# A change to a kernel

A Trainium2 kernel in raw Bass. Each change is traced through the code before it is run; then its result is given, and at the end why.

## The inputs

The reference program's inputs, by name, type and shape:

~~~text
x: float32 [2, 512, 128]
cond_1024: float32 [2, 128]
L0_cond_wi: float32 [128, 128]
L0_cond_ni: float32 [128]
L0_cond_wf: float32 [128, 128]
L0_cond_nf: float32 [128]
L0_cond_wg: float32 [128, 128]
L0_cond_ng: float32 [128]
L0_cond_wo: float32 [128, 128]
L0_cond_no_: float32 [128]
L0_cond_gn: float32 [128]
L0_cond_wm1: float32 [1024, 128]
L0_cond_nm1: float32 [128]
L0_cond_wm2: float32 [128, 512]
L0_cond_nm2: float32 [512]
L0_cond_wa0: float32 [128, 128]
L0_cond_na0: float32 [128]
L0_cond_wa1: float32 [1152, 128]
L0_cond_na1: float32 [128]
L0_cond_wa2: float32 [128, 576]
L0_cond_na2: float32 [576]
L0_cond_wa3: float32 [768, 128]
L0_cond_ba3: float32 [768]
L0_cond_na3: float32 [128]
L0_cond_wr: float32 [768]
L0_cond_wa4: float32 [768, 768]
L0_cond_ba4: float32 [768]
L0_cond_na4: float32 [768]
L1_cond_Wqkv: float32 [128, 384]
L1_cond_Wproj: float32 [128, 128]
L1_cond_bproj: float32 [128]
L1_cond_W1: float32 [128, 512]
L1_cond_b1: float32 [512]
L1_cond_W2: float32 [512, 128]
L1_cond_b2: float32 [128]
L1_cond_g1: float32 [128]
L1_cond_be1: float32 [128]
L1_cond_g2: float32 [128]
L1_cond_be2: float32 [128]
L1_cond_Wada: float32 [128, 768]
L1_cond_bada: float32 [768]
~~~

## The kernel

This version passes the check below. Parts that the changes do not touch are left out, as marked.

~~~python
from contextlib import ExitStack
import numpy as np
import concourse.bass as bass
import concourse.mybir as mybir
FP32 = mybir.dt.float32
BF16 = mybir.dt.bfloat16
ALU = mybir.AluOpType
ACT = mybir.ActivationFunctionType
AX = mybir.AxisListType
P = 128
B = 2
L = 512
D = 128
NT = L // P
H = 16
HD = D // H
MLP = 4 * D
ADA = 576
ADAC = -(-ADA // P)
OUT6 = 6 * D
OC = OUT6 // P
MAGIC = 12582912.0
CLIP = 1e-5
BIG = -1e30
def _spans(*items):
    at, out = 0, {}
    for name, width in items:
        out[name] = (at, at + width)
        at += width
    return out, at
CW, CW_N = _spans(("wa0", D), ("wa1", 2 * ADA), ("wa2", ADAC * D), ("wa3", OUT6))
MW, MW_N = _spans(("wi", D), ("wf", D), ("wg", D), ("wo", D), ("wm1", 2 * MLP), ("wm2", MLP))
LW, LW_N = _spans(("Wada", OUT6), ("Wqkv", 3 * D), ("Wproj", D), ("W1", MLP), ("W2", MLP))
CR, CR_N = _spans(("c", D), ("na0", D), ("na1", D), ("na2", ADAC * P), ("na3", D), ("ba3", OUT6),
                  ("wr", OUT6), ("na4", OUT6), ("sel", 2 * P))
BR, BR_N = _spans(("ni", D), ("nf", D), ("ng", D), ("gn", D), ("no", D), ("nm1", D), ("nm2", MLP),
                  ("ba4", OUT6))
CC, CC_N = _spans(("cT", B), ("g", 2), ("be", 2), ("b1", 4), ("bada", 4))
R1, R1_N = _spans(("bproj", D), ("b2", D), ("bgate", 2 * D))
KC, KC_N = _spans(("ident", P), ("maskQ", P), ("maskK", P))
MAIN = ["wi", "wf", "wg", "wo", "wm1", "wm2"]
WCOL = {n: i for i, n in enumerate(["wa0", "wa1", "wa2", "wa3", "wi", "wf", "wg", "wo", "wm1", "wm2", "wa4"])}
WCOUNT = {"wa0": D * D, "wa1": 2 * ADA * D, "wa2": D * ADA, "wa3": OUT6 * D, "wi": D * D, "wf": D * D,
          "wg": D * D, "wo": D * D, "wm1": 2 * MLP * D, "wm2": D * MLP, "wa4": OUT6 * OUT6}
Q_PART = [0, 0, 1, 1, 0, 2]
K_PART = [0, 1, 0, 1, 2, 0]
SROWS = HD * len(Q_PART)
XROWS = SROWS + 3
HG = 4
NG = H // HG
QK_SCALE = (HD ** -0.5, 1.0)
S_ITEMS = [(0, 0, 4), (1, 0, 2), (1, 2, 2)] + [(2, j, 1) for j in range(HG)] + [(3, j, 1) for j in range(HG)]
N_GROUPS = B * NG
def _rotation():
    order = []
    for n in range(N_GROUPS + 1):
        for i in range(len(S_ITEMS)):
            if n < N_GROUPS:
                order.append((n, i))
            if i == 2 and n >= 1:
                order.append((n - 1, "maxima"))
    return {what: k for k, what in enumerate(order)}
NUMBER = _rotation()
S_BANKS = (4, 5, 7)
E_OLD = {2: 3, 4: 4}
E_NEW = {6: 0, 8: 1, 10: 2}
PV_AT = {5: 0, 7: 1, 9: 2, 10: 3}
SEMAPHORES = ["atT_pe", "atT_ready", "at_pe", "attn_ready", "c_gate", "c_mean", "c_mm", "c_q", "c_root", "c_row",
    "c_scale", "c_ssq", "c_tr", "c_xq", "consts_set", "dq4_pe", "dve_seq", "fT_pe", "fT_ready", "f_ready",
    "g_ready", "gate_pe", "gelu_ready", "h_ready", "hrow_pe", "i_ready", "ld_bcast", "ld_col",
    "ld_const", "ld_l1", "ld_mainw", "ld_rows", "ld_x", "ln_root", "ln_var", "m_mean", "m_mm", "m_q",
    "m_root", "m_ssq", "m_tr", "m_xq", "masks_ready", "mod_pe", "mod_ready", "mx_ready", "niT_pe",
    "ni_ready", "nm_ready", "o_ready", "p_ready", "par_ready", "part0", "part1", "part2",
    "pr_pe", "prod_ready", "pv_pe", "pv_ready", "qk_pe", "rest_ready", "s_pe", "s_used",
    "sg_ready", "silu_c", "st_pe", "stack_init", "stored", "uhT_pe", "uh_ready", "v_pe", "v_ready",
    "w1_pe", "w2_pe", "wm1_pe", "wm2_pe", "wsum_ready", "wtot_pe", "x2_ready", "xh_ready", "xhatT_pe",
    "xhat_ready", "xmT_ready", "y_ready"]
def build(nc, x, cond_w, wa4, cond_rows, main_w, l1_w, bcast_rows, cols, rows1, consts, out):
    with ExitStack() as ctx:
        def allocator(stack):
            return lambda name, shape, dt=FP32: stack.enter_context(nc.sbuf_tensor(name, shape, dt))
        ps = ctx.enter_context(nc.psum_tensor("ps", [P, 8 * 512], FP32))
        def bank(i, n=1):
            return ps[:, i * 512:(i + n) * 512]
        sb = allocator(ctx)
        k_f = sb("k_f", [P, KC_N])
        k_b = sb("k_b", [P, KC_N], BF16)
# ... lines 88 to 98 left out
        scT = sb("scT", [P, B])
        modc = sb("modc", [P, 4, B])
        gcol = sb("gcol", [P, 2, B])
        scol = sb("scol", [P, 2, B])
        wproj_g = sb("wproj_g", [P, B, D])
        bproj_g = sb("bproj_g", [1, B, D])
        w2_g = sb("w2_g", [P, B, MLP])
        b2_g = sb("b2_g", [1, B, D])
        xmT = [sb(f"xmT{b}", [P, L]) for b in range(B)]
        part = [[[sb(f"part{b}{i}{p}", [P, L], BF16) for p in range(3)] for i in range(2)] for b in range(B)]
        rest = [[sb(f"rest{b}{i}", [P, L]) for i in range(2)] for b in range(B)]
        negmax = [sb(f"negmax{i}", [P, NT, HG]) for i in range(2)]
        nmrest = sb("nmrest", [P, NT, HG])
        nmpart = [sb(f"nmpart{i}", [P, NT, 3, HG], BF16) for i in range(2)]
        nmT = [sb(f"nmT{i}", [3 * HG, L], BF16) for i in range(2)]
        pvs = [sb(f"pvs{i}", [P, L]) for i in range(2)]
        rden = [sb(f"rden{i}", [P, NT * HG, 1]) for i in range(2)]
        attn = [sb(f"attn{b}", [P, NT, D]) for b in range(B)]
        main = ExitStack()
        mt = allocator(main)
        mwq = mt("mwq", [P, MW_N], BF16)
        brow = mt("brow", [P, BR_N])
# ... lines 121 to 127 left out
        minv = [mt(f"minv{b}", [P, 3, NT]) for b in range(B)]
        dq = [mt(f"dq{b}", [P, 3, NT]) for b in range(B)]
        junk = mt("junk", [P, 2 * ADA])
        wsum = mt("wsum", [P, 16])
        wmean = mt("wmean", [P, 16])
        winv = mt("winv", [P, 16])
        cond = ExitStack()
        ct = allocator(cond)
        cw = ct("cw", [P, CW_N])
# ... lines 137 to 148 left out
        dq4 = ct("dq4", [P, B])
        cond.close()
        mlp = ExitStack()
        lt = allocator(mlp)
        mx = [lt(f"mx{b}", [P, NT, D]) for b in range(B)]
        u3 = [lt(f"u3{b}", [P, 3, NT, D]) for b in range(B)]
        xq3 = [lt(f"xq3{b}", [P, 3, L], BF16) for b in range(B)]
        fg = [lt(f"fg{b}", [P, 3, NT, D]) for b in range(B)]
        fT = [lt(f"fT{b}", [P, L]) for b in range(B)]
        hT = [lt(f"hT{b}", [P, L]) for b in range(B)]
        orow = [lt(f"orow{b}", [P, NT, D]) for b in range(B)]
        sg = [[lt(f"sg{b}{i}", [P, MLP]) for i in range(2)] for b in range(B)]
        prod = [lt(f"prod{b}", [P, NT, MLP]) for b in range(B)]
        uh = [lt(f"uh{b}", [P, NT, MLP]) for b in range(B)]
        xh = [lt(f"xh{b}", [P, MLP // P, L], BF16) for b in range(B)]
        mlp.close()
        main.close()
        QS = [sb(f"QS{b}", [64, H, L], BF16) for b in range(B)]
        KS = [sb(f"KS{b}", [64, H, L], BF16) for b in range(B)]
        V1 = [sb(f"V1{b}", [P, NT, H, 32]) for b in range(B)]
        PT = [sb(f"PT{i}", [P, 5, 1024]) for i in range(2)]
        hid = [PT[b][:, 0:2, :].rearrange("p a n -> p (a n)") for b in range(B)]
        S = {n: ctx.enter_context(nc.semaphore(n)) for n in SEMAPHORES}
        ld_cw = [ctx.enter_context(nc.semaphore(f"ld_cw{i}")) for i in range(4)]
        q_stacked, k_stacked, nm_stacked = ([ctx.enter_context(nc.semaphore(f"{n}_stacked{i}")) for i in range(2)]
                                            for n in ("q", "k", "nm"))
        ld_w4 = [ctx.enter_context(nc.semaphore(f"ld_w4{i}")) for i in range(2)]
        ident = k_f[:, slice(*KC["ident"])]
        ident_b = k_b[:, slice(*KC["ident"])]
        maskq_b = k_b[:, slice(*KC["maskQ"])]
        maskk_b = k_b[:, slice(*KC["maskK"])]
        def tok(t, n=D):
            return slice(t * n, (t + 1) * n)
        def tiles(b):
            return slice(b * NT, (b + 1) * NT)
        def over_tiles(v):
            return v.unsqueeze(1).to_broadcast([P, NT, v.shape[-1]])
        def brow_of(name):
            return brow[:, slice(*BR[name])]
        def crow_of(name, n=None):
            a, z = CR[name]
            return crow[:, a:z if n is None else a + n]
        def par_of(b, i):
            return over_tiles(par[:, b, i * D:(i + 1) * D])
        def cs_of(k, i, j=1):
            return cs[:, k, i:i + j]
        def mean_of(name, p=P):
            return wmean[0:p, WCOL[name]:WCOL[name] + 1]
        def weights(name, c=None):
            a, z = (CW if name in CW else MW)[name]
            n = {"wa2": D, "wm2": D}.get(name, z - a)
            return (cwq if name in CW else mwq)[:, a + (c or 0) * n:a + (c or 0) * n + n]
        COND = [(D, 1, "na0", "wa0", D, 0), (D, 1, "na1", "wa1", 2 * ADA, 1), (ADA, ADAC, "na2", "wa2", D, 0),
                (D, 1, "na3", "wa3", OUT6, 1), (OUT6, OC, "na4", "wa4", OUT6, 0)]
        RMS = 5
        block = ctx.enter_context(nc.Block())
        @block.sync
        def _(sp):
            sp.dma_start(crow[:, :], cond_rows).then_inc(S["ld_rows"], 16)
            for i, name in enumerate(("wa0", "wa1", "wa2", "wa3")):
                sp.dma_start(cw[:, slice(*CW[name])], cond_w[:, slice(*CW[name])]).then_inc(ld_cw[i], 16)
                if i == 0:
                    sp.dma_start(k_f[:, :], consts).then_inc(S["ld_const"], 16)
                    sp.dma_start(ccol[:, :], cols).then_inc(S["ld_col"], 16)
            sp.dma_start(xs[:, :, :], x.rearrange("p (t d) -> p t d", d=D)).then_inc(S["ld_x"], 16)
            half = OC // 2
            for i in range(2):
                sp.dma_start(w4[:, half * i:half * (i + 1), :],
                             wa4[:, half * i * OUT6:half * (i + 1) * OUT6].rearrange("p (c n) -> p c n", n=OUT6)
                             ).then_inc(ld_w4[i], 16)
            sp.dma_start(mw[:, :], main_w).then_inc(S["ld_mainw"], 16)
            sp.dma_start(brow[:, :], bcast_rows.to_broadcast([P, BR_N])).then_inc(S["ld_bcast"], 16)
            sp.dma_start(row1[:, :], rows1).then_inc(S["ld_l1"], 16)
            sp.dma_start(lw[:, :], l1_w).then_inc(S["ld_l1"], 16)
            for b in range(B):
                sp.wait_ge(S["stack_init"], 2)
                for i, (stack, parts, done) in enumerate(((QS, Q_PART, q_stacked), (KS, K_PART, k_stacked))):
                    for want in range(3):
                        sp.wait_ge((S["part0"], S["part1"], S["part2"])[want], 2 * b + i + 1)
                        for slot in [s for s, p in enumerate(parts) if p == want]:
                            sp.dma_start(stack[b][slot * HD:(slot + 1) * HD, :, :],
                                         part[b][i][want][:, :]
                                         ).then_inc(done[b], 16)
            for n in range(B * NG):
                b, g = divmod(n, NG)
                sp.wait_ge(S["s_used"], NUMBER[n, "maxima"] + 1)
                sp.dma_start(QS[b][SROWS:XROWS, g * HG:(g + 1) * HG, :],
                             nmT[n % 2][:, :]
                             ).then_inc(nm_stacked[n % 2], 16)
            for b in range(B):
                sp.wait_ge(S["y_ready"], b + 1)
                sp.dma_start(out[:, b * NT * D:(b + 1) * NT * D].rearrange("p (t d) -> p t d", d=D),
                             xs[:, tiles(b), :]).then_inc(S["stored"], 16)
            sp.wait_ge(S["stored"], 16 * B)
        @block.gpsimd
        def _(pool):
            nc.gpsimd.memset(ones[:, :], 1.0).then_inc(S["consts_set"], 1)
            nc.gpsimd.memset(mhalf[:, :], -0.5).then_inc(S["consts_set"], 1)
            nc.gpsimd.memset(cu[:, :], 0.0).then_inc(S["consts_set"], 1)
            pool.wait_ge(S["consts_set"], 3)
            def root(r, v):
                return nc.gpsimd.tensor_tensor(r, v, mhalf[0:v.shape[0], 0:v.shape[-1]], ALU.pow)
            for n, k in enumerate((0, 1, 2, 3, RMS, 4)):
                pool.wait_ge(S["c_mean"], n + 1)
                root(cs_of(k, 2), cs_of(k, 1)).then_inc(S["c_root"], 1)
                if n == 1:
                    pool.wait_ge(S["ln_var"], 1)
                    root(rstd[:, :], veps[:, :]).then_inc(S["ln_root"], 1)
            for stage in range(3):
                for b in range(B):
                    pool.wait_ge(S["m_mean"], B * stage + b + 1)
                    root(rms[b][:, stage, :], vms[b][:, stage, :]).then_inc(S["m_root"], 1)
            for b in range(B):
                pool.wait_ge(S["ln_var"], 1 + b + 1)
                root(rstd[:, tiles(b)], veps[:, tiles(b)]).then_inc(S["ln_root"], 1)
            for stage in range(3, 5):
                for b in range(B):
                    pool.wait_ge(S["m_mean"], B * stage + b + 1)
                    root(rms[b][:, stage, :], vms[b][:, stage, :]).then_inc(S["m_root"], 1)
            for b in range(B):
                pool.wait_ge(S["ln_var"], 3 + b + 1)
                root(rstd[:, tiles(b)], veps[:, tiles(b)]).then_inc(S["ln_root"], 1)
            pool.wait_ge(S["x2_ready"], B)
            pool.wait_ge(S["ln_root"], 3 + B)
            for b in range(B):
                nc.gpsimd.memset(KS[b][32:64, :, :], 1.0).then_inc(S["stack_init"], 1)
            pool.wait_ge(S["stack_init"], B)
            for b in range(B):
                nc.gpsimd.memset(V1[b][:, :, :, HD + 1:32], 0.0).then_inc(S["stack_init"], 1)
                nc.gpsimd.memset(V1[b][:, :, :, HD:HD + 1], 1.0).then_inc(S["stack_init"], 1)
            for b in range(B):
                pool.wait_ge(S["ln_var"], 5 + b + 1)
                root(rstd[:, tiles(b)], veps[:, tiles(b)]).then_inc(S["ln_root"], 1)
        @block.scalar
        def _(act):
            def magnitudes(src, name, c=0):
                nc.scalar.activation(junk[:, 0:src.shape[-1]], src, ACT.Abs,
                                     accum_out=wsum[:, WCOL[name] + c:WCOL[name] + c + 1]
                                     ).then_inc(S["wsum_ready"], 1)
# ... lines 288 to 292 left out
            nc.scalar.activation(junk[0:B, 0:D], cy[:, 0:D], ACT.Square, accum_out=cs_of(0, 0)).then_inc(S["c_ssq"], 1)
            for i, name in enumerate(("wa0", "wa1", "wa2", "wa3")):
                act.wait_ge(ld_cw[i], 16)
                act.wait_ge(S["c_ssq"], 1)
# ... lines 297 to 339 left out
            ssqs = [0]
            def squares(src, b, stage, width=D, ts=range(NT)):
                ring = 4 if width == D else 2
                for t in ts:
                    old = ssqs[0] - (ring - 1 if width == D or ssqs[0] > 4 * B * NT else 0)
                    if old > 0:
                        act.wait_ge(S["m_ssq"], old)
                    at = ssqs[0] % ring * width
                    nc.scalar.activation(junk[:, at:at + width], src(t), ACT.Square,
                                         accum_out=ssq[b][:, stage, t:t + 1]).then_inc(S["m_ssq"], 1)
                    ssqs[0] += 1
            def to_columns(dst, src, n):
                act.wait_ge(S["m_tr"], n + 1)
                nc.scalar.activation(dst, src, ACT.Copy, bias=-MAGIC).then_inc(S["m_xq"], 1)
            for b in range(B):
                act.wait_ge(S["mx_ready"], b + 1)
                squares(lambda t: mx[b][:, t, :], b, 0)
            for b in range(B):
                for j in range(3):
                    to_columns(xq3[b][:, j, :], bank(4 * b + j), 3 * b + j)
            def gate(b, j, fn, done):
                act.wait_ge(S["m_mm"], 3 * b + j + 1)
                for t in range(NT):
                    ins = nc.scalar.activation(fg[b][:, j, t, :], bank(4 * b + (3, 0, 1)[j])[:, tok(t)], fn,
                                               scale=dq[b][:, j, t:t + 1])
                ins.then_inc(done, 1)
            for b in range(B):
                gate(b, 1, ACT.Sigmoid, S["f_ready"])
# ... lines 368 to 373 left out
            for b in range(B):
                act.wait_ge(S["hrow_pe"], b + 1)
                squares(lambda t: bank(4 * b)[:, tok(t)], b, 1)
            for b in range(B):
                act.wait_ge(S["o_ready"], b + 1)
                squares(lambda t: orow[b][:, t, :], b, 2)
            for b in range(B):
                to_columns(xq3[b][:, 0, :], bank(4 * b + 1), 6 + b)
            for b in range(B):
                act.wait_ge(S["mx_ready"], B + b + 1)
                squares(lambda t: mx[b][:, t, :], b, 3)
            for b in range(B):
                to_columns(xq3[b][:, 1, :], bank(4 * b + 3), 8 + b)
            for t in range(NT + 1):
                for b in range(B):
                    if t < NT:
                        act.wait_ge(S["wm1_pe"], B * t + b + 1)
                        if t >= 2:
                            act.wait_ge(S["prod_ready"], B * (t - 2) + b + 1)
                        nc.scalar.activation(sg[b][t % 2][:, :], bank(4 * b + 2 * (t % 2)), ACT.Silu,
                                             scale=dq[b][:, 0, t:t + 1]).then_inc(S["sg_ready"], 1)
                    if t >= 1:
                        act.wait_ge(S["prod_ready"], B * (t - 1) + b + 1)
                        squares(lambda t: prod[b][:, t, :], b, 4, MLP, [t - 1])
            for b in range(B):
                act.wait_ge(S["uhT_pe"], b + 1)
                for c in range(MLP // P):
                    nc.scalar.activation(xh[b][:, c, :], bank(4 * b + c), ACT.Copy, bias=-MAGIC
                                         ).then_inc(S["xh_ready"], 1)
            for b in range(B):
                act.wait_ge(S["xhatT_pe"], b + 1)
                act.wait_ge(S["mod_ready"], 1)
                nc.scalar.activation(xmT[b][:, :], bank(4 * b + 1), ACT.Identity, bias=scol[:, 0, b:b + 1],
                                     scale=gcol[:, 0, b:b + 1]).then_inc(S["xmT_ready"], 1)
            for b in range(B):
                for i in range(2):
                    act.wait_ge(S["qk_pe"], 2 * b + i + 1)
                    nc.scalar.activation(part[b][i][0][:, :], bank(4 * b + 2 + i), ACT.Copy,
                                         scale=QK_SCALE[i]).then_inc(S["part0"], 1)
                for i in range(2):
                    act.wait_ge(S["rest_ready"], 2 * b + i + 1)
                    nc.scalar.activation(part[b][i][1][:, :], rest[b][i][:, :], ACT.Copy).then_inc(S["part1"], 1)
                act.wait_ge(S["v_pe"], b + 1)
                act.wait_ge(S["stack_init"], 3 * B)
                nc.scalar.activation(V1[b][:, :, :, 0:HD].rearrange("p t h d -> p (t h) d"),
                                     bank(4 * b).rearrange("p (n d) -> p n d", d=HD), ACT.Copy
                                     ).then_inc(S["v_ready"], 1)
            def exp_slot(n, s):
                if s == 0 and n >= 2:
                    act.wait_ge(S["pv_pe"], n - 1)
                use = 5 * n + s
                act.wait_ge(S["st_pe"], use + 1)
                nc.scalar.activation(PT[n % 2][:, s, :], bank(2 * (use % 2), 2), ACT.Exp
                                     ).then_inc(S["p_ready"], 1)
            for n in range(N_GROUPS + 3):
                if n >= 3:
                    act.wait_ge(S["pv_pe"], n - 2)
                    if n >= 5:
                        act.wait_ge(S["at_pe"], n - 4)
                    nc.scalar.activation(pvs[(n - 3) % 2][:, :], bank(6), ACT.Copy).then_inc(S["pv_ready"], 1)
# ... lines 434 to 444 left out
            for b in range(B):
                for c in range(MLP // P):
                    act.wait_ge(S["w1_pe"], 4 * b + c + 1)
                    nc.scalar.activation(hid[b][:, c * L:(c + 1) * L], bank(4 * b + (c + 3) % 4), ACT.Gelu,
# ... lines 449 to 451 left out
        def _(dve):
            seq = [0]
            def then(ins):
                seq[0] += 1
                ins.then_inc(S["dve_seq"], 1)
                dve.wait_ge(S["dve_seq"], seq[0])
            V = nc.vector
            def means(first, n, total, count_of):
                dve.wait_ge(S["wtot_pe"], total)
                for j in range(n):
                    c = first + j
                    then(V.tensor_scalar(wmean[:, c:c + 1], bank(4 if first == 4 else 7)[:, c:c + 1], 1.0 / count_of[j], CLIP,
                                         ALU.mult, ALU.max))
                then(V.reciprocal(winv[:, first:first + n], wmean[:, first:first + n]))
            def ternary(dst, src, name):
                inv = winv[:, WCOL[name]:WCOL[name] + 1]
                n = src.shape[-1]
                then(V.tensor_scalar(dst, src, inv, 0.5, ALU.mult, ALU.is_gt))
                then(V.tensor_scalar(neg[:, 0:n], src, inv, -0.5, ALU.mult, ALU.is_lt))
                then(V.tensor_tensor(dst, dst, neg[:, 0:n], ALU.subtract))
            def ln_stats(ts, eps):
                for t in ts:
                    V.bn_stats(bnst[:, t, :], xs[:, t, :]).then_inc(S["dve_seq"], 1)
                    seq[0] += 1
                dve.wait_ge(S["dve_seq"], seq[0])
                for t in ts:
                    V.bn_aggr(bnmv[:, t, :], bnst[:, t, :]).then_inc(S["dve_seq"], 1)
                    seq[0] += 1
                dve.wait_ge(S["dve_seq"], seq[0])
                V.tensor_scalar(veps[:, ts[0]:ts[-1] + 1], bnmv[:, ts[0]:ts[-1] + 1, 1], eps, None, ALU.add
                                ).then_inc(S["ln_var"], 1)
            def ln_apply(ts, n, done=None):
                dve.wait_ge(S["ln_root"], n)
                for t in ts:
                    ins = V.tensor_scalar(xhat[:, t, :], xs[:, t, :], bnmv[:, t, 0:1], rstd[:, t:t + 1],
                                          ALU.subtract, ALU.mult)
                    if done is not None and t == ts[-1]:
                        ins.then_inc(done, 1)
                    elif t == ts[-1]:
                        then(ins)
            def c_mean(k, n, i, eps):
                dve.wait_ge(S["c_ssq"], i)
                V.tensor_scalar(cs_of(k, 1), cs_of(k, 0), 1.0 / n, eps, ALU.mult, ALU.add).then_inc(S["c_mean"], 1)
            def c_quantise(k, i):
                n, chunks, _, w, _, _ = COND[k]
                then(V.tensor_reduce(cs_of(k, 3), cu[:, 0:n], AX.X, ALU.max, apply_absolute_value=True))
                dve.wait_ge(S["c_root"], i)
                then(V.scalar_tensor_tensor(cs_of(k, 4), cs_of(k, 1), CLIP / 127, cs_of(k, 2), ALU.mult, ALU.mult))
                then(V.scalar_tensor_tensor(cs_of(k, 5), cs_of(k, 3), 1.0 / 127, cs_of(k, 4), ALU.mult, ALU.max))
                then(V.reciprocal(cs_of(k, 6), cs_of(k, 5)))
                V.tensor_scalar(cq[:, 0:chunks * P], cu[:, 0:chunks * P], cs_of(k, 6), MAGIC, ALU.mult, ALU.add
                                ).then_inc(S["c_q"], 1)
            def row_done(ins, i):
                ins.then_inc(S["c_row"], 1)
                dve.wait_ge(S["c_row"], i)
            def c_scale(k):
                n, chunks, _, w, _, _ = COND[k]
                V.scalar_tensor_tensor(cs_of(k, 7), cs_of(k, 5), mean_of(w, B), cs_of(k, 2), ALU.mult, ALU.mult
                                       ).then_inc(S["c_scale"], 1)
            def c_columns(k):
                chunks = COND[k][1]
                dve.wait_ge(S["c_tr"], k + 1)
                V.tensor_scalar(cxq[:, 0:chunks, :].rearrange("p c b -> p (c b)"), bank(6)[:, 0:chunks * B],
                                MAGIC, None, ALU.subtract).then_inc(S["c_xq"], 1)
# ... lines 516 to 619 left out
            def modulate(b, i):
                then(V.scalar_tensor_tensor(mx[b][:, :, :], par_of(b, i + 1), 1.0, xhat[:, tiles(b), :],
                                            ALU.add, ALU.mult))
                V.tensor_tensor(mx[b][:, :, :], mx[b][:, :, :], par_of(b, i), ALU.add).then_inc(S["mx_ready"], 1)
            def m_mean(b, stage, width=D, eps=1e-8):
                dve.wait_ge(S["m_ssq"], (B * stage + b + 1) * NT if width == D else B * NT * (stage + 1) - (B - 1 - b))
                V.tensor_scalar(vms[b][:, stage, :], ssq[b][:, stage, :], 1.0 / width, eps, ALU.mult, ALU.add
                                ).then_inc(S["m_mean"], 1)
            def m_steps(b, stage, names):
                n = len(names)
                dve.wait_ge(S["m_root"], B * stage + b + 1)
                then(V.scalar_tensor_tensor(guard[b][:, :], vms[b][:, stage, :], CLIP / 127, rms[b][:, stage, :],
                                            ALU.mult, ALU.mult))
                then(V.scalar_tensor_tensor(stepq[b][:, 0:n, :], amax[b][:, 0:n, :], 1.0 / 127,
                                            guard[b][:, :].unsqueeze(1).to_broadcast([P, n, NT]),
                                            ALU.mult, ALU.max))
                then(V.reciprocal(minv[b][:, 0:n, :], stepq[b][:, 0:n, :]))
                for j, name in enumerate(names):
                    V.scalar_tensor_tensor(dq[b][:, j, :], stepq[b][:, j, :], mean_of(name), rms[b][:, stage, :],
                                           ALU.mult, ALU.mult)
            def m_quantise(b, j):
                for t in range(NT):
                    ins = V.tensor_scalar(u3[b][:, j, t, :], u3[b][:, j, t, :], minv[b][:, j, t:t + 1], MAGIC,
                                          ALU.mult, ALU.add)
                ins.then_inc(S["m_q"], 1)
# ... lines 645 to 682 left out
            for b in range(B):
                m_steps(b, 2, ["wo"])
                m_quantise(b, 0)
            def residual(b, src, i, done=None):
                then_n = [V.scalar_tensor_tensor(mx[b][:, t, :], src[:, tok(t)], dq[b][:, 0, t:t + 1],
                                                 par[:, b, i * D:(i + 1) * D], ALU.mult, ALU.mult)
                          for t in range(NT)]
                then(then_n[-1])
                ins = V.tensor_tensor(xs[:, tiles(b), :], xs[:, tiles(b), :], mx[b][:, :, :], ALU.add)
                if done is not None:
                    seq_wait(ins, done, b + 1)
                else:
                    then(ins)
            def seq_wait(ins, done, value):
                ins.then_inc(done, 1)
                dve.wait_ge(done, value)
            for b in range(B):
                dve.wait_ge(S["m_mm"], 6 + b + 1)
# ... lines 701 to 705 left out
            for b in range(B):
                dve.wait_ge(S["mx_ready"], B + b + 1)
                then(V.tensor_tensor(u3[b][:, 0, :, :], mx[b][:, :, :], over_tiles(brow_of("nm1")), ALU.mult))
                m_mean(b, 3)
                then(V.tensor_reduce(amax[b][:, 0, :], u3[b][:, 0, :, :], AX.X, ALU.max, apply_absolute_value=True))
            for b in range(B):
                m_steps(b, 3, ["wm1"])
                m_quantise(b, 0)
            for t in range(NT):
                for b in range(B):
                    dve.wait_ge(S["sg_ready"], B * t + b + 1)
                    V.scalar_tensor_tensor(prod[b][:, t, :], bank(4 * b + 2 * (t % 2) + 1), dq[b][:, 0, t:t + 1],
                                           sg[b][t % 2][:, :], ALU.mult, ALU.mult).then_inc(S["prod_ready"], 1)
                    dve.wait_ge(S["prod_ready"], B * t + b + 1)
                    then(V.tensor_tensor(uh[b][:, t, :], prod[b][:, t, :], brow_of("nm2"), ALU.mult))
                    then(V.tensor_reduce(amax[b][:, 0, t:t + 1], uh[b][:, t, :], AX.X, ALU.max,
                                         apply_absolute_value=True))
            for b in range(B):
                m_mean(b, 4, MLP)
            for b in range(B):
                m_steps(b, 4, ["wm2"])
                for t in range(NT):
                    V.tensor_scalar(uh[b][:, t, :], uh[b][:, t, :], minv[b][:, 0, t:t + 1], MAGIC,
                                    ALU.mult, ALU.add).then_inc(S["uh_ready"], 1)
            for b in range(B):
                dve.wait_ge(S["wm2_pe"], b + 1)
                residual(b, bank(4 * b), 5, S["x2_ready"])
                ln_stats(list(range(b * NT, b * NT + NT)), 1e-5)
            for b in range(B):
                ln_apply(list(range(b * NT, b * NT + NT)), 3 + b + 1, S["xhat_ready"])
            for b in range(B):
                for i in range(2):
                    dve.wait_ge(S["part0"], 2 * b + i + 1)
                    V.scalar_tensor_tensor(rest[b][i][:, :], bank(4 * b + 2 + i), QK_SCALE[i], part[b][i][0][:, :],
                                           ALU.mult, ALU.subtract).then_inc(S["rest_ready"], 1)
                for i in range(2):
                    dve.wait_ge(S["part1"], 2 * b + i + 1)
                    V.tensor_tensor(part[b][i][2][:, :], rest[b][i][:, :], part[b][i][1][:, :], ALU.subtract
                                    ).then_inc(S["part2"], 1)
            def row_maxima(n, i):
                qt, h0, nh = S_ITEMS[i]
                k = NUMBER[n, i]
                w = (qt + 1) * P
                dve.wait_ge(S["s_pe"], k + 1)
                V.tensor_reduce(negmax[n % 2][:, qt, h0:h0 + nh],
                                bank(S_BANKS[k % 3])[:, 0:nh * w].rearrange("p (h w) -> p h w", w=w),
                                AX.X, ALU.max, negate=True).then_inc(S["s_used"], 1)
            def split_maxima(n):
                nm, pt = negmax[n % 2], nmpart[n % 2]
                dve.wait_ge(S["s_used"], NUMBER[n, len(S_ITEMS) - 1] + 1)
                then(V.tensor_copy(pt[:, :, 0, :], nm[:, :, :]))
                then(V.tensor_tensor(nmrest[:, :, :], nm[:, :, :], pt[:, :, 0, :], ALU.subtract))
                then(V.tensor_copy(pt[:, :, 1, :], nmrest[:, :, :]))
                V.tensor_tensor(pt[:, :, 2, :], nmrest[:, :, :], pt[:, :, 1, :], ALU.subtract
                                ).then_inc(S["nm_ready"], 1)
            def copy_maxima(n):
                k = NUMBER[n, "maxima"]
                dve.wait_ge(S["s_pe"], k + 1)
                if n >= 2:
                    dve.wait_ge(nm_stacked[n % 2], 16 * (n // 2))
                V.tensor_copy(nmT[n % 2][:, :], bank(S_BANKS[k % 3])[0:3 * HG, 0:L // 2].bitcast(BF16)
                              ).then_inc(S["s_used"], 1)
            def divide(n):
                b, g = divmod(n, NG)
                dve.wait_ge(S["at_pe"], n + 1)
                src = bank(6).rearrange("p (n w) -> p n w", w=32)
                then(V.reciprocal(rden[n % 2][:, :, :], src[:, :, HD:HD + 1]))
                V.tensor_tensor(attn[b][:, :, g * HG * HD:(g + 1) * HG * HD].rearrange("p t (h d) -> p t h d", d=HD),
                                src[:, :, 0:HD].rearrange("p (t h) d -> p t h d", h=HG),
                                rden[n % 2][:, :, :].rearrange("p (t h) d -> p t h d", h=HG)
                                .to_broadcast([P, NT, HG, HD]), ALU.mult).then_inc(S["attn_ready"], 1)
            for n in range(N_GROUPS + 3):
                for i in range(len(S_ITEMS)):
# ... lines 779 to 799 left out
        def _(pe):
            T = nc.tensor
            def totals(first, n, sums):
                pe.wait_ge(S["wsum_ready"], sums)
                bk = 4 if first == 4 else 7
                T.matmul(bank(bk)[:, first:first + n], ones[:, :], wsum[:, first:first + n], start=True, stop=True
                         ).then_inc(S["wtot_pe"], 1)
            def c_transpose(k):
                pe.wait_ge(S["c_q"], k + 1)
                for c in range(COND[k][1]):
                    ins = T.transpose(bank(6)[:, c * B:(c + 1) * B], cq[:, tok(c)], ident[0:B, 0:B])
                ins.then_inc(S["c_tr"], 1)
            def c_product(k):
                n, chunks, _, w, n_out, bk = COND[k]
                pe.wait_ge(S["c_xq"], k + 1)
                for a in range(0, n_out, 512):
                    z = min(a + 512, n_out)
                    for c in range(chunks):
                        ins = T.matmul(bank(bk + a // 512)[0:B, 0:z - a], cxq[:, c, :], weights(w, c)[:, a:z],
                                       start=(c == 0), stop=(c == chunks - 1))
                ins.then_inc(S["c_mm"], 1)
# ... lines 821 to 865 left out
            ins.then_inc(S["gate_pe"], 1)
            def to_columns(dst, src, done):
                for t in range(NT):
                    ins = T.transpose(dst[:, tok(t)], src(t), ident)
                ins.then_inc(done, 1)
            def rows_product(b, dst, j, name, done):
                for t in range(NT):
                    ins = T.matmul(dst[:, tok(t)], xq3[b][:, j, tok(t)], weights(name), start=True, stop=True)
                ins.then_inc(done, 1)
            pe.wait_ge(S["mod_ready"], 1)
            for b in range(B):
# ... lines 877 to 918 left out
            for b in range(B):
                pe.wait_ge(S["xh_ready"], 4 * (b + 1))
                for t in range(NT):
                    for c in range(MLP // P):
                        ins = T.matmul(bank(4 * b)[:, tok(t)], xh[b][:, c, tok(t)], weights("wm2", c),
                                       start=(c == 0), stop=(c == MLP // P - 1))
                ins.then_inc(S["wm2_pe"], 1)
            for b in range(B):
                pe.wait_ge(S["xhat_ready"], b + 1)
                to_columns(bank(4 * b + 1), lambda t: xhat[:, b * NT + t, :], S["xhatT_pe"])
            a = LW["Wqkv"][0]
            for b in range(B):
                pe.wait_ge(S["xmT_ready"], b + 1)
                for i in range(2):
                    T.matmul(bank(4 * b + 2 + i), lw[:, a + i * D:a + (i + 1) * D], xmT[b][:, :],
                             start=True, stop=True).then_inc(S["qk_pe"], 1)
                for t in range(NT):
                    ins = T.matmul(bank(4 * b)[:, tok(t)], xmT[b][:, tok(t)], lw[:, a + 2 * D:a + 3 * D],
                                   start=True, stop=True)
                ins.then_inc(S["v_pe"], 1)
            def score_item(n, i):
                b, g = divmod(n, NG)
                k = NUMBER[n, i]
                qt, h0, nh = S_ITEMS[i]
                w = (qt + 1) * P
                if k >= 3:
                    pe.wait_ge(S["s_used"], k - 2)
                if i == 0:
                    pe.wait_ge(q_stacked[b], 16 * len(Q_PART))
                    pe.wait_ge(k_stacked[b], 16 * len(K_PART))
                    pe.wait_ge(S["part2"], 2 * B)
                    pe.wait_ge(S["v_ready"], B)
                for j in range(nh):
                    h = g * HG + h0 + j
                    dst = bank(S_BANKS[k % 3])[:, j * w:(j + 1) * w]
                    T.matmul(dst, QS[b][0:SROWS, h, tok(qt)], KS[b][0:SROWS, h, 0:w], start=True, stop=False)
                    ins = T.matmul(dst[:, w - P:w], ident_b, maskq_b, start=False, stop=True)
                ins.then_inc(S["s_pe"], 1)
            def maxima(n):
                k = NUMBER[n, "maxima"]
                pe.wait_ge(S["s_used"], k - 2)
                pe.wait_ge(S["nm_ready"], n + 1)
                dst = bank(S_BANKS[k % 3])[0:3 * HG, 0:L // 2].bitcast(BF16)
                for t in range(NT):
                    ins = T.transpose(dst[:, tok(t)], nmpart[n % 2][:, t, :, :].rearrange("p a h -> p (a h)"), ident_b)
                ins.then_inc(S["s_pe"], 1)
            def exp_slot(n, s):
                b, g = divmod(n, NG)
                use = 5 * n + s
                if s == 0:
                    pe.wait_ge(nm_stacked[n % 2], 16 * (n // 2 + 1))
                if use >= 2:
                    pe.wait_ge(S["p_ready"], use - 1)
                ks = [(s, 0, 0), (s, 1, L), (s, 3, L + 3 * P)] if s < 4 else [(j, 2, 2 * P * j) for j in range(HG)]
                for j, kt, at in ks:
                    h = g * HG + j
                    dst = bank(2 * (use % 2), 2)[:, at:at + L - kt * P]
                    T.matmul(dst, KS[b][0:XROWS, h, tok(kt)], QS[b][0:XROWS, h, kt * P:L], start=True, stop=False)
                    ins = T.matmul(dst[:, 0:P], ident_b, maskk_b, start=False, stop=True)
                ins.then_inc(S["st_pe"], 1)
            def values(n, kt):
                b, g = divmod(n, NG)
                if kt == 0:
                    pe.wait_ge(S["p_ready"], 5 * (n + 1))
                    if n:
                        pe.wait_ge(S["attn_ready"], n)
                for j in range(HG):
                    at = (0, L, 4096 + 2 * P * j, L + 3 * P)[kt] + (0 if kt == 2 else 1024 * j)
                    src = PT[n % 2][:, :, :].rearrange("p s n -> p (s n)")[:, at:at + L - kt * P]
                    ins = T.matmul(bank(6)[32 * j:32 * (j + 1), kt * P:L], V1[b][:, kt, g * HG + j, :], src,
                                   start=(kt == 0), stop=(kt == NT - 1))
                if kt == NT - 1:
                    ins.then_inc(S["pv_pe"], 1)
            def values_rows(n):
                pe.wait_ge(S["pv_ready"], n + 1)
                to_columns(bank(6), lambda t: pvs[n % 2][:, tok(t)], S["at_pe"])
            for n in range(N_GROUPS + 3):
                for i in range(len(S_ITEMS)):
                    if n < N_GROUPS:
                        score_item(n, i)
                    if i == 2 and 1 <= n <= N_GROUPS:
                        maxima(n - 1)
                    if i in E_OLD and 2 <= n <= N_GROUPS + 1:
                        exp_slot(n - 2, E_OLD[i])
                    if i in E_NEW and 1 <= n <= N_GROUPS:
                        exp_slot(n - 1, E_NEW[i])
                    if i == 3 and n >= 3:
                        values_rows(n - 3)
                    if i in PV_AT and 2 <= n <= N_GROUPS + 1:
                        values(n - 2, PV_AT[i])
            for b in range(B):
                pe.wait_ge(S["attn_ready"], B * NG)
                to_columns(bank(4 * b), lambda t: attn[b][:, t, :], S["atT_pe"])
            for b in range(B):
                pe.wait_ge(S["atT_ready"], b + 1)
# ... lines 1014 to 1021 left out
            for b in range(B):
                pe.wait_ge(S["xmT_ready"], B + b + 1)
                for c in range(MLP // P):
                    T.matmul(bank(4 * b + (c + 3) % 4), lw[:, a + c * P:a + (c + 1) * P], xmT[b][:, :],
                             start=True, stop=True).then_inc(S["w1_pe"], 1)
            for b in range(B):
                pe.wait_ge(S["gelu_ready"], 4 * (b + 1))
# ... lines 1029 to 1035 left out
def kernel(**inputs):
# ... lines 1037 to 1042 left out
    def chunks(w):
        return w.reshape(-1, P, w.shape[1]).transpose(1, 0, 2).reshape(P, -1)
    def pad(v, n):
        return _np.concatenate([v, _np.zeros((n - v.shape[0],) + v.shape[1:], v.dtype)])
    def rows2(v):
        return _np.broadcast_to(v, (B, v.shape[-1]))
# ... lines 1049 to 1071 left out
    for name, v in packed.items():
        v = _np.ascontiguousarray(v)
        arrays[f"in_{name}"] = v
        args.append(nc.dram_tensor(f"in_{name}", v.shape, _mybir.dt.from_np(v.dtype), kind="ExternalInput").ap())
    args.append(nc.dram_tensor("out_rows", (P, B * NT * D), FP32, kind="ExternalOutput").ap())
# ... lines 1077 to 1081 left out
~~~

## The check

Each version is built for the chip and then run in the instruction-level simulator with its race detector on. The run must end, and the outputs must be finite and agree with the reference within bounds. A version can fail by a data race, a semaphore race, a deadlock, NaN or inf, wrong values, a read of memory that it has not written, or a refusal by the build. The simulator fills memory that was never written with NaN and refuses most reads of bytes that still belong to an earlier tile.

## Change 1, to the kernel above

~~~diff
--- before.py
+++ after.py
@@ -21,6 +21,7 @@
 OC = OUT6 // P
 MAGIC = 12582912.0
 CLIP = 1e-5
+BF16_ONES = 1.0 + 2.0 ** -9 - 2.0 ** -16
 BIG = -1e30
 def _spans(*items):
     at, out = 0, {}
@@ -46,6 +47,7 @@
 K_PART = [0, 1, 0, 1, 2, 0]
 SROWS = HD * len(Q_PART)
 XROWS = SROWS + 3
+ROWS = P // B
 HG = 4
 NG = H // HG
 QK_SCALE = (HD ** -0.5, 1.0)
@@ -105,8 +107,7 @@
         w2_g = sb("w2_g", [P, B, MLP])
         b2_g = sb("b2_g", [1, B, D])
         xmT = [sb(f"xmT{b}", [P, L]) for b in range(B)]
-        part = [[[sb(f"part{b}{i}{p}", [P, L], BF16) for p in range(3)] for i in range(2)] for b in range(B)]
-        rest = [[sb(f"rest{b}{i}", [P, L]) for i in range(2)] for b in range(B)]
+        QS = [sb(f"QS{b}", [P, H, L], BF16) for b in range(B)]
         negmax = [sb(f"negmax{i}", [P, NT, HG]) for i in range(2)]
         nmrest = sb("nmrest", [P, NT, HG])
         nmpart = [sb(f"nmpart{i}", [P, NT, 3, HG], BF16) for i in range(2)]
@@ -158,15 +159,20 @@
         hT = [lt(f"hT{b}", [P, L]) for b in range(B)]
         orow = [lt(f"orow{b}", [P, NT, D]) for b in range(B)]
         sg = [[lt(f"sg{b}{i}", [P, MLP]) for i in range(2)] for b in range(B)]
-        prod = [lt(f"prod{b}", [P, NT, MLP]) for b in range(B)]
+        prod = [[lt(f"prod{b}{i}", [P, MLP]) for i in range(2)] for b in range(B)]
         uh = [lt(f"uh{b}", [P, NT, MLP]) for b in range(B)]
         xh = [lt(f"xh{b}", [P, MLP // P, L], BF16) for b in range(B)]
         mlp.close()
         main.close()
-        QS = [sb(f"QS{b}", [64, H, L], BF16) for b in range(B)]
-        KS = [sb(f"KS{b}", [64, H, L], BF16) for b in range(B)]
-        V1 = [sb(f"V1{b}", [P, NT, H, 32]) for b in range(B)]
-        PT = [sb(f"PT{i}", [P, 5, 1024]) for i in range(2)]
+        KS = sb("KS", [P, H, L], BF16)
+        V1 = [sb(f"V1{b}", [P, NT, H, HD + 1]) for b in range(B)]
+        PT = [sb("PT0", [P, 5, 1024])]
+        splitting = ExitStack()
+        st = allocator(splitting)
+        part = [[[st(f"part{b}{i}{p}", [P, L], BF16) for p in range(3)] for i in range(2)] for b in range(B)]
+        rest = [[st(f"rest{b}{i}", [P, L]) for i in range(2)] for b in range(B)]
+        splitting.close()
+        PT.append(sb("PT1", [P, 5, 1024]))
         hid = [PT[b][:, 0:2, :].rearrange("p a n -> p (a n)") for b in range(B)]
         S = {n: ctx.enter_context(nc.semaphore(n)) for n in SEMAPHORES}
         ld_cw = [ctx.enter_context(nc.semaphore(f"ld_cw{i}")) for i in range(4)]
@@ -221,18 +227,18 @@
             sp.dma_start(row1[:, :], rows1).then_inc(S["ld_l1"], 16)
             sp.dma_start(lw[:, :], l1_w).then_inc(S["ld_l1"], 16)
             for b in range(B):
-                sp.wait_ge(S["stack_init"], 2)
-                for i, (stack, parts, done) in enumerate(((QS, Q_PART, q_stacked), (KS, K_PART, k_stacked))):
+                sp.wait_ge(S["stack_init"], B + 1)
+                for i, (stack, parts, done) in enumerate(((QS, Q_PART, q_stacked), ((KS, KS), K_PART, k_stacked))):
                     for want in range(3):
                         sp.wait_ge((S["part0"], S["part1"], S["part2"])[want], 2 * b + i + 1)
                         for slot in [s for s, p in enumerate(parts) if p == want]:
-                            sp.dma_start(stack[b][slot * HD:(slot + 1) * HD, :, :],
-                                         part[b][i][want][:, :]
+                            first = b * ROWS + slot * HD
+                            sp.dma_start(stack[b][first:first + HD, :, :], part[b][i][want][:, :]
                                          ).then_inc(done[b], 16)
             for n in range(B * NG):
                 b, g = divmod(n, NG)
                 sp.wait_ge(S["s_used"], NUMBER[n, "maxima"] + 1)
-                sp.dma_start(QS[b][SROWS:XROWS, g * HG:(g + 1) * HG, :],
+                sp.dma_start(QS[b][b * ROWS + SROWS:b * ROWS + XROWS, g * HG:(g + 1) * HG, :],
                              nmT[n % 2][:, :]
                              ).then_inc(nm_stacked[n % 2], 16)
             for b in range(B):
@@ -258,6 +264,8 @@
                 for b in range(B):
                     pool.wait_ge(S["m_mean"], B * stage + b + 1)
                     root(rms[b][:, stage, :], vms[b][:, stage, :]).then_inc(S["m_root"], 1)
+                if stage < B:
+                    nc.gpsimd.memset(QS[stage][:, :, :].bitcast(FP32), 0.0).then_inc(S["stack_init"], 1)
             for b in range(B):
                 pool.wait_ge(S["ln_var"], 1 + b + 1)
                 root(rstd[:, tiles(b)], veps[:, tiles(b)]).then_inc(S["ln_root"], 1)
@@ -270,11 +278,8 @@
                 root(rstd[:, tiles(b)], veps[:, tiles(b)]).then_inc(S["ln_root"], 1)
             pool.wait_ge(S["x2_ready"], B)
             pool.wait_ge(S["ln_root"], 3 + B)
-            for b in range(B):
-                nc.gpsimd.memset(KS[b][32:64, :, :], 1.0).then_inc(S["stack_init"], 1)
-            pool.wait_ge(S["stack_init"], B)
-            for b in range(B):
-                nc.gpsimd.memset(V1[b][:, :, :, HD + 1:32], 0.0).then_inc(S["stack_init"], 1)
+            nc.gpsimd.memset(KS[:, :, :].bitcast(FP32), BF16_ONES).then_inc(S["stack_init"], 1)
+            for b in range(B):
                 nc.gpsimd.memset(V1[b][:, :, :, HD:HD + 1], 1.0).then_inc(S["stack_init"], 1)
             for b in range(B):
                 pool.wait_ge(S["ln_var"], 5 + b + 1)
@@ -394,7 +399,7 @@
                                              scale=dq[b][:, 0, t:t + 1]).then_inc(S["sg_ready"], 1)
                     if t >= 1:
                         act.wait_ge(S["prod_ready"], B * (t - 1) + b + 1)
-                        squares(lambda t: prod[b][:, t, :], b, 4, MLP, [t - 1])
+                        squares(lambda t: prod[b][t % 2][:, :], b, 4, MLP, [t - 1])
             for b in range(B):
                 act.wait_ge(S["uhT_pe"], b + 1)
                 for c in range(MLP // P):
@@ -405,6 +410,7 @@
                 act.wait_ge(S["mod_ready"], 1)
                 nc.scalar.activation(xmT[b][:, :], bank(4 * b + 1), ACT.Identity, bias=scol[:, 0, b:b + 1],
                                      scale=gcol[:, 0, b:b + 1]).then_inc(S["xmT_ready"], 1)
+            act.wait_ge(S["x2_ready"], B)
             for b in range(B):
                 for i in range(2):
                     act.wait_ge(S["qk_pe"], 2 * b + i + 1)
@@ -414,13 +420,16 @@
                     act.wait_ge(S["rest_ready"], 2 * b + i + 1)
                     nc.scalar.activation(part[b][i][1][:, :], rest[b][i][:, :], ACT.Copy).then_inc(S["part1"], 1)
                 act.wait_ge(S["v_pe"], b + 1)
-                act.wait_ge(S["stack_init"], 3 * B)
                 nc.scalar.activation(V1[b][:, :, :, 0:HD].rearrange("p t h d -> p (t h) d"),
                                      bank(4 * b).rearrange("p (n d) -> p n d", d=HD), ACT.Copy
                                      ).then_inc(S["v_ready"], 1)
             def exp_slot(n, s):
                 if s == 0 and n >= 2:
                     act.wait_ge(S["pv_pe"], n - 1)
+                if s == 0 and n == 1:
+                    for b in range(B):
+                        act.wait_ge(q_stacked[b], 16 * len(Q_PART))
+                        act.wait_ge(k_stacked[b], 16 * len(K_PART))
                 use = 5 * n + s
                 act.wait_ge(S["st_pe"], use + 1)
                 nc.scalar.activation(PT[n % 2][:, s, :], bank(2 * (use % 2), 2), ACT.Exp
@@ -714,10 +723,12 @@
             for t in range(NT):
                 for b in range(B):
                     dve.wait_ge(S["sg_ready"], B * t + b + 1)
-                    V.scalar_tensor_tensor(prod[b][:, t, :], bank(4 * b + 2 * (t % 2) + 1), dq[b][:, 0, t:t + 1],
+                    if t >= 2:
+                        dve.wait_ge(S["m_ssq"], 4 * B * NT + B * (t - 2) + b + 1)
+                    V.scalar_tensor_tensor(prod[b][t % 2][:, :], bank(4 * b + 2 * (t % 2) + 1), dq[b][:, 0, t:t + 1],
                                            sg[b][t % 2][:, :], ALU.mult, ALU.mult).then_inc(S["prod_ready"], 1)
                     dve.wait_ge(S["prod_ready"], B * t + b + 1)
-                    then(V.tensor_tensor(uh[b][:, t, :], prod[b][:, t, :], brow_of("nm2"), ALU.mult))
+                    then(V.tensor_tensor(uh[b][:, t, :], prod[b][t % 2][:, :], brow_of("nm2"), ALU.mult))
                     then(V.tensor_reduce(amax[b][:, 0, t:t + 1], uh[b][:, t, :], AX.X, ALU.max,
                                          apply_absolute_value=True))
             for b in range(B):
@@ -945,13 +956,14 @@
                     pe.wait_ge(S["s_used"], k - 2)
                 if i == 0:
                     pe.wait_ge(q_stacked[b], 16 * len(Q_PART))
-                    pe.wait_ge(k_stacked[b], 16 * len(K_PART))
+                    for c in range(B):
+                        pe.wait_ge(k_stacked[c], 16 * len(K_PART))
                     pe.wait_ge(S["part2"], 2 * B)
                     pe.wait_ge(S["v_ready"], B)
                 for j in range(nh):
                     h = g * HG + h0 + j
                     dst = bank(S_BANKS[k % 3])[:, j * w:(j + 1) * w]
-                    T.matmul(dst, QS[b][0:SROWS, h, tok(qt)], KS[b][0:SROWS, h, 0:w], start=True, stop=False)
+                    T.matmul(dst, QS[b][:, h, tok(qt)], KS[:, h, 0:w], start=True, stop=False)
                     ins = T.matmul(dst[:, w - P:w], ident_b, maskq_b, start=False, stop=True)
                 ins.then_inc(S["s_pe"], 1)
             def maxima(n):
@@ -973,7 +985,7 @@
                 for j, kt, at in ks:
                     h = g * HG + j
                     dst = bank(2 * (use % 2), 2)[:, at:at + L - kt * P]
-                    T.matmul(dst, KS[b][0:XROWS, h, tok(kt)], QS[b][0:XROWS, h, kt * P:L], start=True, stop=False)
+                    T.matmul(dst, KS[:, h, tok(kt)], QS[b][:, h, kt * P:L], start=True, stop=False)
                     ins = T.matmul(dst[:, 0:P], ident_b, maskk_b, start=False, stop=True)
                 ins.then_inc(S["st_pe"], 1)
             def values(n, kt):
@@ -985,7 +997,7 @@
                 for j in range(HG):
                     at = (0, L, 4096 + 2 * P * j, L + 3 * P)[kt] + (0 if kt == 2 else 1024 * j)
                     src = PT[n % 2][:, :, :].rearrange("p s n -> p (s n)")[:, at:at + L - kt * P]
-                    ins = T.matmul(bank(6)[32 * j:32 * (j + 1), kt * P:L], V1[b][:, kt, g * HG + j, :], src,
+                    ins = T.matmul(bank(6)[32 * j:32 * j + HD + 1, kt * P:L], V1[b][:, kt, g * HG + j, :], src,
                                    start=(kt == 0), stop=(kt == NT - 1))
                 if kt == NT - 1:
                     ins.then_inc(S["pv_pe"], 1)
~~~

### Trace

1. The diff, hunk by hunk.
 - Constants `BF16_ONES` and `ROWS` = 64 are added.
 - `QS` moves to the base stack as [128,16,512] bf16, while `part` and `rest` leave it.
 - `prod` becomes two [P,512] slots per b.
 - `KS` becomes one [128,16,512] tensor; `V1` narrows from 32 columns to 9; `part`/`rest` now share space with `PT1`.
 - SP: waits for `stack_init` ≥ 3 and writes at row offset b*64, for the stacked parts and for `nmT`.
 - Pool: memsets of `QS` after stages 0 and 1, one `KS` memset, and two ones-column memsets of `V1`.
 - ACT: `squares` reads the `prod` ring; an `x2_ready` wait is added; the `stack_init` wait before the `V1` write is removed; stacked waits are added at n == 1.
 - DVE: `m_ssq` wait for t ≥ 2, and `prod` ring indices.
 - PE: waits for both `k_stacked`, uses 128-row operands, and `values` outputs 9 rows per quadrant.

2. Is `BF16_ONES` two bf16 ones? The pair is 0x3F803F80. Its mantissa is 0x3F80 = 16256 = 2^14 − 2^7, and divided by 2^23 that is 2^-9 − 2^-16. The value is exact in fp32, so each half is 1.0.

3. Do 128-row contractions give the same scores? QS[0] has data in rows 0..47 and maxima in 48..50; all else is zero. QS[1] has 64..111 and 112..114. KS holds b = 0 in 0..47, b = 1 in 64..111, ones elsewhere. The other batch's rows meet zeros, and rows 51..63 are 1 × 0. Scores of group n now read row 48 for heads of g, while the DMA of group n writes it. That DMA waits for `NUMBER[n, "maxima"] + 1`; the maxima transpose follows every score of n on PE, and DVE waits for its `s_pe`. Hence the rows are still zero at the scores, and for exp they carry the maxima via `nm_stacked`. The values agree.

4. Can KS be read half filled? `for c in range(B)` waits for 96 on both `k_stacked` semaphores before the first score. The zero and ones fills come before the DMAs through `stack_init` ≥ B + 1 = 3: QS[0] → 1, QS[1] → 2, KS → 3. Pool's queue runs in order, so 3 means KS is done. No other printed instruction increments it in between.

5. The `prod` ring. At t = 2, b = 0, DVE waits for 32 + 0 + 0 + 1 = 33, the square of (t = 0, b = 0). At t = 3, b = 1 it waits for 32 + 2 + 1 + 1 = 36, the square of (1, 1). ACT issues (0,0) in its trip t = 1, needing only `prod_ready` ≥ 1, so no cycle arises. `uh` reads the slot on DVE and `then` waits for it. The slot is free when it is rewritten.

6. `part`/`rest` lie over main-phase buffers and under `PT1`. Before the first ACT write, `act.wait_ge(S["x2_ready"], B)` holds until both residuals are complete, which follow the wm2 product and all its inputs. DVE writes `rest` only after `part0`. For PT1, group 1's slot 0 waits for both batches' `q_stacked` = 96 and `k_stacked` = 96. Those DMAs read all parts, and each part2 follows the reads of `rest` and part1. That aliasing closes. PT0's first use follows scores that themselves need `q_stacked[0]` and both `k_stacked`.

7. Space. The base gains 32768 and loses 12288 + 8192 = 20480 bytes per partition, so +12288; the MLP phase gives back 8192. The attention phase falls: KS loses 16384, V1 loses 11776. Other allocations are in the omitted lines, so the total cannot be formed.

8. Does the 9-row output leave unwritten PSUM for `pvs`, which copies all of bank(6)? The K/Q product for b = 1, i = 0 wrote `bank(4 * b + 2 + i)` = bank 6 over 128 rows and 512 columns. Rows 32j + 9..31 are therefore stale but finite. After the transpose they become columns 9..31 of each 32, which `divide` never reads (`0:HD` and `HD:HD + 1`). Column tiles still start at 32j. The Trainium skill's PSUM page says a `first_mm` clears bits per bank and quadrant, so kt = 0 overwrites and later kt add. The result is good.

9. `V1` column 8: who writes it, and what makes PE wait? The writer is Pool:
 `nc.gpsimd.memset(V1[b][:, :, :, HD:HD + 1], 1.0).then_inc(S["stack_init"], 1)`, giving values 4 and 5. The reader is `T.matmul(bank(6)[32 * j:32 * j + HD + 1, ...], V1[b][:, kt, g * HG + j, :], src, ...)`, all 9 columns. Before the change, ACT's `act.wait_ge(S["stack_init"], 3 * B)` = 6 covered every memset, and its `v_ready` passed that order to PE. The line is removed.

10. Does any other path close it? SP's wait is for 3, satisfied by KS alone, so `q_stacked`/`k_stacked` say nothing of increments 4 and 5. `v_ready` now shows only that ACT wrote columns 0..7, bytes disjoint from column 8. `p_ready` follows from `st_pe`, which follows from the stacks and `nm_stacked`. `pv_pe` and `attn_ready` come later. Pool's next signal after the V1 memsets is `ln_root` after `ln_var` 5 + b + 1, the final normalisation, beyond attention. The Trainium skill's overview says engines run independently and synchronise only through semaphores; Pool having been issued the memsets early is no order against PE. Omitted PE and ACT lines are unchanged, and the printed attention body of PE, from scores to `values`, holds no `stack_init` wait.

11. Practical timing: the memsets are short and `values(0, 0)` runs much later, so values would probably be right. A race detector still sees a Pool write and a PE read of the same V1 bytes with no ordering.

12. Weighing: the aliasing, the ring and the merged stacks hold by lines found. The one fault is the ones column of V1, unordered with the `values` matmul on every schedule since the removal of the ACT wait. The forecast is a data race on V1; an uninitialised read is only a less likely timing of the same fault.

Verdict before the run: it fails with a data race (chance of passing: 9 in 100).

### Result

The version failed with a data race.

~~~text
RaceCondition: Single-core race (core 0)
READ(V10) without proper synchronization with prior op WRITE(V10) which is Pool instruction #33, but this READ is only synchronized with Pool instructions through #32.
Prior Instruction I-178 :  PL Memset out=[dt.float32@V10_set+8:[[576, 128], [9, 64]]] mode=Const constant=1065353216  update:S[stack_init]++1
Current Instruction I-2128 :  PE Matmult wait:S[p_ready]>=5 out=[dt.float32@ps_set+3072:[[4096, 9], [1, 512]]] in=[dt.float32@PT0_set:[[5120, 128], [1, 512]], dt.float32@V10_set:[[576, 128], [1, 9]]] start_tensor_calc=True stop_tensor_calc=False tile_size=(128, 32) tile_position=(0, 0) 
~~~

## Trying a fix

Steps 9 and 10 found it: Pool #33, I-178, is the `V10` ones-column memset, PE's I-2128 its unordered reader. Only #32, the `KS` memset, is covered. A wait for all five `stack_init` increments, `2 * B + 1`, must return before ACT's `v_ready`, covering `V11` too.

~~~diff
--- before.py
+++ after.py
@@ -421,4 +421,5 @@
                     nc.scalar.activation(part[b][i][1][:, :], rest[b][i][:, :], ACT.Copy).then_inc(S["part1"], 1)
                 act.wait_ge(S["v_pe"], b + 1)
+                act.wait_ge(S["stack_init"], 2 * B + 1)
                 nc.scalar.activation(V1[b][:, :, :, 0:HD].rearrange("p t h d -> p (t h) d"),
                                      bank(4 * b).rearrange("p (n d) -> p n d", d=HD), ACT.Copy
~~~

The count is two `QS` memsets, one `KS` memset and two `V1` memsets, so 5 is reachable and final. ACT's `v_ready` then carries both ones columns to PE, which waits for `v_ready` ≥ 2 before the first score. Those memsets wait for nothing that ACT issues later, so no cycle appears. No space is added. A later fault that this race hid, in the `PT1` aliasing or the nine-row output, remains the chief risk. Chance of passing: 87 in 100.

The patched version passed the check.

The pass confirms that ACT's wait for all five increments closes the race; the patched version was not run on a chip. It cures the fault. ACT's copy into columns 0..7 again waits for both ones-column memsets, whose bytes it does not touch. PE's waits at `i == 0` in `score_item` would be another place. No hunk of the change was tested alone.

## Why change 1 failed

Rule, from the message: a PE read must be ordered by some wait after the Pool write. In the passing kernel ACT's `act.wait_ge(S["stack_init"], 3 * B)` = 6 covered the same memset, and `v_ready` passed that on to PE.

By the Trainium skill's architecture page engines synchronise only through semaphores, so the order is missing on a chip too. Whether wrong data would appear there is open; it was not run.

The trace in hindsight. Steps 9 and 10 decided it: they named the deleted ACT wait, increments 4 and 5 and the reading matmul.

Step 5 is false in "needing only `prod_ready` ≥ 1". Before the square of (0, 0), ACT also passes `wm1_pe` ≥ 3 and the Silu of t = 1, and `squares` waits for `m_ssq` ≥ 32, since `ssqs[0]` is 32 and not above it. The ring's absence of a cycle thus also rests on left-out PE lines for `wm1_pe`.

Step 11's timing is a guess, not run. Step 7 rests on left-out allocations; the patched version's pass settles that the build accepts the space, and that the check accepts the aliasing and the `prod` ring.

To carry over. When a wait is deleted because one write that it ordered is gone, check which other writes it also ordered, for readers on other engines too, and count which increment values the remaining waits of each reading engine, direct or through other engines, actually reach.
